# A change to a kernel

A Trainium2 kernel in raw Bass. Each change is traced through the code before it is run; then its result is given, and at the end why.

## The inputs

From the reference program:

~~~python
kernel_name = 'mk_metaformer_d2_conv_nhwc256_r4_b4b6c2'
~~~

The reference program's inputs, by name, type and shape:

~~~text
x: float32 [4, 16, 16, 64]
L0_conv_in_w: float32 [64, 64]
L0_conv_in_b: float32 [64]
L0_conv_out_w: float32 [64, 64]
L0_conv_out_b: float32 [64]
L0_conv_off_w: float32 [64, 144]
L0_conv_off_b: float32 [144]
L0_conv_mask_w: float32 [64, 72]
L0_conv_mask_b: float32 [72]
L0_conv_dw_k: float32 [64, 1, 3, 3]
L0_conv_bn_g: float32 [64]
L0_conv_bn_b: float32 [64]
L0_conv_bn_m: float32 [64]
L0_conv_bn_v: float32 [64]
L0_ffn_gate_w: float32 [64, 8]
L0_ffn_gate_b: float32 [8]
L0_ffn_W1: float32 [8, 64, 128]
L0_ffn_b1: float32 [8, 128]
L0_ffn_W2: float32 [8, 128, 64]
L0_ffn_b2: float32 [8, 64]
L1_conv_w_init: float32 [1, 1, 64, 64]
L1_conv_b_init: float32 [64]
L1_conv_w_off: float32 [4, 3, 3, 16, 18]
L1_conv_b_off: float32 [4, 18]
L1_conv_w_dw: float32 [4, 3, 3, 1, 144]
L1_conv_b_dw: float32 [4, 144]
L1_conv_w_pw: float32 [4, 1, 1, 144, 16]
L1_conv_b_pw: float32 [4, 16]
L1_ffn_gate_w: float32 [64, 8]
L1_ffn_gate_b: float32 [8]
L1_ffn_w1: float32 [8, 64, 256]
L1_ffn_b1: float32 [8, 256]
L1_ffn_w2: float32 [8, 256, 64]
L1_ffn_b2: float32 [8, 64]
~~~

## The kernel

This version passes the check below. Parts that the changes do not touch are left out, as marked.

~~~python
from contextlib import ExitStack
import concourse.bass as bass
from concourse import mybir
# ... lines 4 to 10 stand in the diff
B, H, W, C = 4, 16, 16, 64
P = 128
J = B * H * W // P
HC = J
HJ = J // 2
K = 9
G0, C0 = 8, 8
G1, C1 = 4, 16
GP0, GP1 = G0 * K, G1 * K
K1 = K + 1
# ... lines 21 to 38 stand in the diff
        t, off = t[0], t[1] + off
    pitch = 1
    for s in t.shape[1:]:
        pitch *= s
    return bass.AP(tensor=t, offset=p0 * pitch + off,
                   ap=[[dims[0][0] * pitch, dims[0][1]]] + [list(d) for d in dims[1:]])
def program(nc, a, out):
    ctx = ExitStack()
    with ctx:
        def sb(name, *shape, dt=F32):
            return ctx.enter_context(nc.sbuf_tensor(name, list(shape), dt))
        sems = {}
        def sem(name):
            if name not in sems:
                sems[name] = ctx.enter_context(nc.semaphore(name))
            return sems[name]
        def scratch(name, reach):
# ... lines 56 to 68 stand in the diff
        x3 = x1
        xn = sb("xn", P, J, 2, C)
        xT = sb("xT", P, J, P)
# ... lines 72 to 75 left out
        mhalf = sb("mhalf", P, J)
        ident = sb("ident", P, P)
        tri = sb("tri", P, P)
        img = sb("img", P, J, C)
        zero = sb("zero", P, 1058)
# ... lines 81 to 99 left out
        both = sb("both", P, C)
# ... lines 101 to 104 left out
        w_i1 = sb("w_i1", P, 2, C)
        w_of = sb("w_of", P, 2, 54)
        w_ob = sb("w_ob", P, 2, 3, 72)
        b_of = sb("b_of", 72, 1)
        w_ta = sb("w_ta", P, G1 * (K + C1 + 1))
        w_tb = sb("w_tb", P, K + C1 + 1)
# ... lines 111 to 114 left out
        b_tb = sb("b_tb", C + 1, C)
        ones = sb("ones", P, P)
# ... lines 117 to 125 stand in the diff
        t2 = sb("t2", P, J, E)
        oh1 = sb("oh1", P, J, E)
        oh2 = sb("oh2", P, J, E)
        ex = sb("ex", P, J, E)
        cw = sb("cw", P, J, E)
        m1 = sb("m1", P, J)
        m2 = sb("m2", P, J)
        den = sb("den", P, J)
        cum = sb("cum", P, J, E)
        total1 = sb("total1", P, E)
        cw_parts = sb("cw_parts", P, J, P, dt=BF16)
        cw_rest = sb("cw_rest", P, J, E)
# ... lines 138 to 152 stand in the diff
        cpad, dwc, x1T, cpad1 = (cm, 0), (cm, 2 * NP0), (o_tok, 0), (cm, 0)
        ox = sb("ox", P, J * GP0)
# ... lines 155 to 160 left out
        BIG = 19760
        big = sb("big", P, BIG)
# ... lines 163 to 172 left out
        def bigv(off, *dims, p=P):
            return V(big, 0, off, [[1, p], *dims])
# ... lines 175 to 177 left out
        AW = TY + D0 * J * GP0
        A_PITCH = N0 * J * G0
        PR = AW + POOL_ROWS * A_PITCH
        assert PR + 512 * PR_SLOTS <= BIG
        AD = N1 * SLAB1
        T1 = AD + 9 * J * GP1
        SM = T1 + 3 * J * 2 * GP1
        SM9 = SM + J * G1 * P
# ... lines 186 to 196 stand in the diff
        def pad_image(copy, n):
            for hf in range(2):
                for b in range(B):
                    last = copy(V(cpad1, C * hf, b * NP0 + (W + 2) * (1 - hf) + 1 + HJ * n,
# ... lines 201 to 203 left out
        def sample_product(eng, i, d, slot):
            ci, py = divmod(i, 3)
            dy, dx = divmod(d, 3)
            j0 = NJ * ci
            if d in S_DVE:
                weights = bank(0, 0, P, [1, 3 * NJ * G1], [0, C1], off=(ci % 2 * 3 + d) * K * NJ * G1 + py * 3 * NJ * G1)
            else:
                weights = bigv(AD + d * J * GP1 + py * 3 * J * G1 + j0 * G1, [J * G1, 3], [1, NJ * G1], [0, C1])
# ... lines 212 to 214 left out
        def dve_weights(eng, ci):
            part = [J * G1, K], [1, NJ * G1]
# ... lines 217 to 228 left out
        def slab_product(eng, w, dst):
            wx, wy = divmod(w, N0)
            if w in POOL_W:
                table = bigv(AW + wx * A_PITCH + wy * J * G0, [1, J * G0], [0, C0])
            else:
                table = bank(wx, 0, P, [1, J * G0], [0, C0], off=wy * J * G0)
# ... lines 235 to 238 left out
        def _(sp):
            def load(dst, name, s="wts"):
                sp.dma_start(dst, a[name]).then_inc(sem(s), 16)
            sp.dma_start(x0[:, :, :], a["x"].rearrange("b (r q) w c -> (b r q w) c", r=H)
                         .rearrange("(p j) c -> p j c", j=J)).then_inc(sem("x_in"), 16)
            for hf in range(2):
                sp.dma_start(w_dc[C * hf:C * hf + C, :], a["dc"]).then_inc(sem("w_conv0"), 16)
            load(w_in[:, :], "w_in", "w_proj0")
            for hf in range(2):
                sp.dma_start(w_om[C * hf:C * hf + C, :], a["om"]).then_inc(sem("w_offm"), 16)
            sp.dma_start(b_om[:, :], V2(a["omb"], [[0, P], [1, 3 * GP0]])).then_inc(sem("w_offm"), 16)
            sp.wait_ge(sem("zero_set"), 1)
# ... lines 251 to 258 stand in the diff
            sp.wait_ge(sem("pads_zero"), 1)
            load(w_10[:, :], "w_10", "w_ffn0")
            load(b_10[:, :], "b_10", "w_ffn0")
            load(w_20[:, :], "w_20", "w_ffn0")
# ... lines 263 to 291 left out
            def general_loads(tag):
                wd = W + 2 * RB
                flag = sp.value_load(flagi[0:1, tag:tag + 1], min_val=0, max_val=1)
                with sp.If(flag > 0):
# ... lines 296 to 299 left out
                    for b in range(B):
                        dst = V2(wide, [[wd * C, H], [HC * C, 2], [1, HC * C]],
                                 off=((b * (H + 2 * RB) + RB) * wd + RB) * C)
                        sp.dma_start(dst, img[32 * b:32 * b + 32, :, :]).then_inc(sem(f"wide_img{tag}"), 16)
                    sp.wait_ge(sem(f"wide_img{tag}"), 16 * B)
                    with sp.Fori(1, NB + 1) as i:
                        sp.wait_ge(sem(f"fslab_used{tag}"), i)
                        for b in range(B):
                            rows = wide.ap()[b, bass.ds(i - 1, H), :, :].rearrange("r w c -> r (w c)")
# ... lines 309 to 312 left out
                with sp.Else():
                    sp.nop()
            sp.wait_ge(sem("pad_zeroed"), 32)
# ... lines 316 to 324 stand in the diff
            image_out(pad1, R1, "img1", "pad1_stored")
# ... lines 326 to 337 stand in the diff
                             x0[:, cols, :]).then_inc(sem("stored"), 16)
            sp.wait_ge(sem("stored"), 16 * len(LAST))
        @block.gpsimd
        def _(pool):
            gp = nc.gpsimd
            n = [0]
            def step(ins):
                n[0] += 1
                ins.then_inc(sem("pool_step"), 1)
                pool.wait_ge(sem("pool_step"), n[0])
            gp.memset(mhalf[:, :], -0.5).then_inc(sem("mhalf"), 1)
            gp.memset(V(cpad, 0, 0, [[1, P], [1, 2 * NP0]]), 0.0).then_inc(sem("cpad_zero"), 1)
            step(gp.memset(ident[:, :], 0.0))
            gp.affine_select(out=ident[:, :], in_=ident[:, :], compare_op=ALU.not_equal, fill=1.0, base=0,
                             pattern=[[-1, P]], channel_multiplier=1).then_inc(sem("ident"), 1)
            gp.memset(zero[:, :], 0.0).then_inc(sem("zero_set"), 1)
            def inv_std(k):
                columns = slice(HJ, J) if k % 2 == 0 else slice(0, HJ)
                pool.wait_ge(sem("mhalf"), 1)
                pool.wait_ge(sem("var"), k)
                gp.tensor_tensor(rstd[:, columns], veps[:, columns], mhalf[:, columns], ALU.pow
                                 ).then_inc(sem("rstd"), 1)
            inv_std(1)
# ... lines 361 to 367 stand in the diff
                last = gp.memset(cval[:, k:k + 1], float(WIN0 - k))
            last.then_inc(sem("cval"), 1)
            pool.wait_ge(sem("slab0"), 128)
            for i, w in enumerate(POOL_W):
# ... lines 372 to 375 left out
                slab_product(gp, w, pool_slot(i, [C0, J * G0], [1, C0])).then_inc(sem("pool_pr0"), 1)
            gp.tensor_copy(ident_bf[:, :], ident[:, :]).then_inc(sem("ident_bf"), 1)
# ... lines 378 to 383 stand in the diff
            step(gp.tensor_tensor(b_rest[:, :], b_20[:, :], b_parts[:, 0, :], ALU.subtract))
            step(gp.tensor_copy(b_parts[:, 1, :], b_rest[:, :]))
            step(gp.tensor_tensor(b_rest[:, :], b_rest[:, :], b_parts[:, 1, :], ALU.subtract))
# ... lines 387 to 390 left out
            gp.iota(pidx[:, 0:1], [[0, 1]], base=0, channel_multiplier=1).then_inc(sem("pidx"), 1)
# ... lines 392 to 399 stand in the diff
                        allow_small_or_imprecise_dtypes=True)
            gp.iota(V(base1, 0, J * GP1, [[1, P], [3 * J * G1, 3], [1, 3 * J * G1]]), [[1, 3], [0, 3 * J * G1]],
                    base=-1, channel_multiplier=0, allow_small_or_imprecise_dtypes=True).then_inc(sem("pidx"), 1)
            gp.memset(ones[:, :], 1.0)
            step(gp.memset(tri[:, :], 1.0))
            gp.affine_select(out=tri[:, :], in_=tri[:, :], compare_op=ALU.is_gt, fill=0.0, base=0,
                             pattern=[[1, P]], channel_multiplier=-1).then_inc(sem("tri"), 1)
# ... lines 407 to 415 left out
            gp.memset(big1e4[:, 2, :], 0.0).then_inc(sem("limits"), 1)
# ... lines 417 to 425 left out
            gp.tensor_tensor(V(w_ua, 0, 0, [[1, P], [K * C1, G1], [C1, K], [1, C1]]),
                             V(w_ta, 0, 0, [[1, P], [K, G1], [1, K], [0, C1]]),
                             V(w_ta, 0, PW, [[1, P], [C1, G1], [0, K], [1, C1]]), ALU.mult).then_inc(sem("w_u"), 1)
            gp.tensor_tensor(V(b_ta, 0, 0, [[1, P], [C1, G1], [1, C1]]), V(w_ta, 0, PW, [[1, P], [C1, G1], [1, C1]]),
                             V(w_ta, 0, BD, [[1, P], [1, G1], [0, C1]]), ALU.mult).then_inc(sem("w_u"), 1)
# ... lines 431 to 433 left out
            for hf in range(NJ):
                step(gp.tensor_tensor(V(w_ub, C * hf, hf * G1 * K * C1, [[1, C], [K * C1, G1], [C1, K], [1, C1]]),
                                      V(w_pg, C * hf, 0, [[1, C], [C1, G1], [0, K], [1, C1]]),
# ... lines 437 to 442 stand in the diff
            gp.tensor_scalar(ml[:, :], val1[:, :], -1.0, None, ALU.mult).then_inc(sem("neg_val1"), 1)
            pool.wait_ge(sem("slab1"), 128)
            k = 0
            for i in range(N_ITEMS):
                for d in S_POOL:
# ... lines 448 to 452 left out
                    sample_product(gp, i, d, k % POOL_SLOTS).then_inc(sem("s_pool"), 1)
# ... lines 454 to 480 stand in the diff
            copy_T(1)
# ... lines 482 to 488 stand in the diff
                          V(dwc, 0, 0, [[1, P], [288, 2], [18, 16], [1, 16]]), ACT.Silu,
                          bias=bn[:, 3:4], scale=bn[:, 2:3]).then_inc(sem("x1T"), 1)
# ... lines 491 to 493 left out
            def distance(src, k):
                nonlocal n_abs
                sc.activation(abx[:, :], src[:, :], ACT.Abs, bias=cval[:, k:k + 1]).then_inc(sem("abx"), 1)
                n_abs += 1
                act.wait_ge(sem("abx"), n_abs)
            def tent_x(k):
# ... lines 500 to 503 left out
                sc.activation(x_tent, abx[:, :], ACT.Relu, bias=1.0, scale=-1.0).then_inc(sem("tentx"), 1)
# ... lines 505 to 512 left out
            for k in range(D0):
# ... lines 514 to 521 left out
                if k == 1:
                    sc.activation(fx[:, :], ox[:, :], ACT.Abs).then_inc(sem("off_abs"), 1)
                    sc.activation(fy[:, :], oy[:, :], ACT.Abs).then_inc(sem("off_abs"), 1)
            act.wait_ge(sem("a_ps"), len(A_ORDER))
            for k in range(D0 - 1, POOL_ROWS):
                sc.copy(bigv(AW + k * A_PITCH, [1, A_PITCH]), bank(k, 0, P, [1, A_PITCH])).then_inc(sem("row_copied"), 1)
# ... lines 528 to 531 left out
            for u in range(2 * E):
                act.wait_ge(sem("h0_ps"), u + 1)
                sc.activation(bigv(u * 512, [1, 512]), bank(u % 4, 0, F0, [1, 512]), ACT.Gelu,
# ... lines 535 to 541 stand in the diff
                if hf == 0:
                    copy_T(4, [0])
            act.wait_ge(sem("imgT_ps"), 1)
            pad_image(sc.copy, 0).then_inc(sem("cpad1"), 1)
            copy_T(4, [1])
            act.wait_ge(sem("img1_ps"), 2)
            sc.copy(V(img, 0, 0, [[1, P], [256, 2], [1, 256]]), bank(2, 0, P, [512, 2], [1, 256])).then_inc(sem("img1"), 1)
# ... lines 549 to 554 left out
            sc.activation(loc1[:, :], u1[:, :], ACT.Abs).then_inc(sem("tent1"), 1)
            act.wait_ge(sem("tent1"), 1)
            sc.activation(loc1[:, :], loc1[:, :], ACT.Relu, bias=1.0, scale=-1.0).then_inc(sem("tent1"), 1)
            for ci in range(NC):
                for n in range(NJ):
                    j = NJ * ci + n
                    act.wait_ge(sem("st_ps"), (NJ + 1) * ci + n + 1)
                    sc.copy(bigv(ST + j * G1 * P, [1, G1 * P]), bank(T_BANK(j), 0, P, [1, G1 * P])).then_inc(sem("st"), 1)
                act.wait_ge(sem("st_ps"), (NJ + 1) * (ci + 1))
                sc.copy(bigv(STB + ci * P, [1, P]), bank(3, 0, P, [1, P])).then_inc(sem("st"), 1)
# ... lines 565 to 589 stand in the diff
            def keep_clock(n, free_bank):
                for _ in range(n):
                    mm(bank(free_bank, 0, P, [1, 512]), ident[:, :], zero[:, 0:512], start=True, stop=True)
            def transposes(k, src, ready, done_before, halves=range(2), m=C):
                pe.wait_ge(sem("ident"), 1)
                for h in halves:
                    pe.wait_ge(sem(ready), 2 * done_before + h + 1)
                    for j in range(HJ * h, HJ * h + HJ):
                        last = tr(bank(h, 0, m, [1, P], off=(j % HJ) * P), src(j), ident[:, :])
                    last.then_inc(sem("xT_ps"), 1)
            def normalised(j):
                return xn[:, j, 0, :]
            def project(w, first_bank, width, done, k, slot=C):
                for j in range(J):
                    if j % HJ == 0:
                        pe.wait_ge(sem("xT"), 2 * k - 1 + j // HJ)
                    last = mm(bank(first_bank + j // HJ, 0, P, [1, width], off=(j % HJ) * slot), xT[0:C + 1, j, :], w,
                              start=True, stop=True)
                    if j % HJ == HJ - 1:
                        last.then_inc(sem(done), 1)
# ... lines 610 to 667 left out
                    pe.wait_ge(sem("xT"), 5 + j // HJ)
                last = mm(bank(4, 0, P, [1, E], off=j * E), bigv(XT2 + j * P, [1, P], p=C), w_g0[0:C, :],
                          start=True, stop=True)
            last.then_inc(sem("gate_ps"), 2)
# ... lines 672 to 688 left out
            def output_pair(k):
                hf, i = divmod(k, E // 2)
                pe.wait_ge(sem("hw"), 2 * k + 2)
                for n in range(2):
                    e = 2 * i + n
                    last = mm(bank(4 + hf, C * n, C * n + C, [1, 512]), w_20[:, C * e:C * e + C],
                              bigv((2 * k + n) * 512, [1, 512]), start=(i == 0 and n == 1), stop=(i == E // 2 - 1),
                              skip_group_check=True)
# ... lines 697 to 705 left out
                hidden_pair(k)
# ... lines 707 to 717 stand in the diff
            biases(0)
# ... lines 719 to 727 left out
                    pe.wait_ge(sem("both"), 1)
# ... lines 729 to 733 left out
                pe.wait_ge(sem("xT"), 7 + n)
                mm(bank(4 + n, 0, P, [1, 512]), w_i1[:, :, :], xT[:, 4 * n:4 * n + 4, :], start=True, stop=True
                   ).then_inc(sem("imgT_ps"), 1)
            pe.wait_ge(sem("w_i1"), 32)
# ... lines 738 to 743 left out
            pe.wait_ge(sem("w_u"), 3)
            pe.wait_ge(sem("w_dp"), 64)
            pe.wait_ge(sem("tri"), 1)
# ... lines 747 to 833 left out
            for ky in (1, 0, 2):
                mm(bank(0, 0, P, [1, J * C]), ident[:, :] if ky == 1 else w_shift[:, SHIFTS.index((ky, 0)), :],
                   bigv(UE + 3 * C1 + ky * C1, [3 * C1, J], [UW, G1], [1, C1]), start=(ky == 1), stop=False,
                   skip_group_check=True)
            for n, (ky, dh) in enumerate(s for s in SHIFTS if s[1]):
                slot, j = (0, J - 1) if dh > 0 else (J + 1, 0)
                last = mm(bank(0, 0, P, [1, C], off=j * C), w_shift[:, SHIFTS.index((ky, dh)), :],
                          bigv(UE + slot * 3 * C1 + ky * C1, [UW, G1], [1, C1]), start=False, stop=(n == 5),
# ... lines 842 to 884 stand in the diff
            n = [0]
            def step(ins):
                n[0] += 1
                ins.then_inc(sem("dve_step"), 1)
                dve.wait_ge(sem("dve_step"), n[0])
# ... lines 890 to 902 left out
                last.then_inc(sem("xn"), 1)
            def layernorm(k, src, eps, dup, before=None):
                for h in range(2):
                    if before is not None:
                        before(h)
                    moments(src, range(HJ * h, HJ * h + HJ))
                    inverse_std(slice(HJ * h, HJ * h + HJ), eps)
                for h in range(2):
                    dve.wait_ge(sem("rstd"), 2 * k - 1 + h)
                    normalise(src, dup, range(HJ * h, HJ * h + HJ))
# ... lines 913 to 924 left out
            dve.wait_ge(sem("xT"), 2)
# ... lines 926 to 1078 left out
            for h in range(2):
                v.tensor_tensor(V(o_tok, 0, 256 * h, [[1, P], [C0, HJ * G0], [1, C0]]),
                                V(ring, 0, SUM0 + 256 * h, [[1, P], [C0, HJ * G0], [1, C0]]),
                                V(r64, 0, HJ * G0 * h, [[1, P], [1, HJ * G0], [0, C0]]), ALU.mult
                                ).then_inc(sem("o_tok"), 1)
            def je(t):
# ... lines 1085 to 1095 stand in the diff
            step(last)
            def residual1(h):
                dve.wait_ge(sem("x1_ps"), h + 1)
                cols = slice(HJ * h, HJ * h + HJ)
                step(v.tensor_tensor(x1[:, cols, :], x0[:, cols, :], bank(2 + h, 0, P, [1, 256]), ALU.add))
            layernorm(2, x1, 1e-5, 2, residual1)
            dve.wait_ge(sem("gate_ps"), 2)
            step(v.tensor_tensor(je(lg), bank(4, 0, P, [E, J], [1, E]), V(b_g0, 0, 0, [[1, P], [0, J], [1, E]]), ALU.add))
            first_of_max(lg, m1, oh1)
            v.tensor_tensor(je(lgw), je(lg), bc(m1), ALU.subtract).then_inc(sem("gate_in"), 1)
# ... lines 1106 to 1119 left out
            v.tensor_copy(cw_parts[:, :, 2 * E:3 * E], je(cw_rest)).then_inc(sem("cw"), 1)
# ... lines 1121 to 1281 left out
            v.tensor_copy(bigv(UE + 2 * UW, [UW, 2], [1, UW]), bank(6, 0, P, [512, 2], [1, UW])).then_inc(sem("u_sb"), 1)
            def residual3(h):
# ... lines 1284 to 1344 stand in the diff
                v.tensor_scalar(masks[1], ys, -BIGV, None, ALU.is_lt)
                step(v.tensor_tensor(masks[2], ys, ys, ALU.not_equal))
# ... lines 1347 to 1352 stand in the diff
    return bass.AP(tensor=t, offset=off, ap=[list(d) for d in dims])
# ... lines 1354 to 1358 left out
A_SLOTS = 3
# ... lines 1360 to 1366 left out
DVE_SUMS = [i for i in range(len(POOL_W)) if i not in LATE_TO_PE]
# ... lines 1368 to 1376 left out
def POOL_FREED(i):
    if i in LATE_TO_PE:
# ... lines 1379 to 1388 stand in the diff
NJ = 2
NC = J // NJ
# ... lines 1391 to 1393 left out
POOL_SLOTS = 8
# ... lines 1395 to 1406 left out
    return sum(len(S_POOL) for n in range(i))
def S_DVE_TO_PE(i):
    return sum(S_DVE_PE(n) for n in range(i))
# ... lines 1410 to 1413 left out
    return sum(len(S_PE(n)) for n in range(i))
# ... lines 1415 to 1423 left out
    return sum(len(S_ADDS(n)) for n in range(i))
# ... lines 1425 to 1428 left out
    return "s_add", S_ADDS_BY(i) + S_ADDS(i).index(("pool", k)) + 1
# ... lines 1430 to 1436 stand in the diff
    from concourse.bass_utils import run_bass_kernel_spmd as _run
    i = {k: np.asarray(v) for k, v in inputs.items()}
    def rows(*parts):
        return np.concatenate(parts, axis=0)
# ... lines 1441 to 1445 left out
    b_of = i["L1_conv_b_off"].reshape(G1, K, 2).transpose(2, 1, 0).reshape(72, 1)
# ... lines 1447 to 1449 left out
    w_ta = np.concatenate([t[:8].reshape(P, -1) for t in (w_dw, w_pw, b_dw)], axis=1)
    w_tb = np.concatenate([np.moveaxis(t[8], 1, 0).reshape(C, -1) for t in (w_dw, w_pw, b_dw)], axis=1)
    data = {
# ... lines 1453 to 1464 left out
        "w_i1": rows(i["L1_conv_w_init"].reshape(C, C), i["L1_conv_b_init"][None]),
        "w_of_a": w_of[:P], "w_of_b": w_of[P:],
        "b_of": b_of,
# ... lines 1468 to 1476 stand in the diff
    for name in INPUTS:
        v = np.ascontiguousarray(data[name])
# ... lines 1479 to 1484 left out
~~~

## The check

Each version is built for the chip and then run in the instruction-level simulator with its race detector on. The run must end, and the outputs must be finite and agree with the reference within bounds. A version can fail by a data race, a semaphore race, a deadlock, NaN or inf, wrong values, a read of memory that it has not written, or a refusal by the build. The simulator fills memory that was never written with NaN and refuses most reads of bytes that still belong to an earlier tile.

## Change 1, to the kernel above

~~~diff
--- before.py
+++ after.py
@@ -4,7 +4,6 @@
 F32 = mybir.dt.float32
 I32 = mybir.dt.int32
 BF16 = mybir.dt.bfloat16
-U32 = mybir.dt.uint32
 ALU = mybir.AluOpType
 ACT = mybir.ActivationFunctionType
 AX = mybir.AxisListType
@@ -21,18 +20,16 @@
 E, F0, F1 = 8, 128, 256
 T = B * H * W
 CAP = -(-5 * B * H * W // (4 * E))
-SLOTS = E * CAP
-ST_N = SLOTS // P
-QE = CAP // ST_N
 WIN0 = 2
 R0 = 1 + WIN0
 R1 = 2
 D0, D1 = 2 * WIN0 + 1, 3
 N0, N1 = 2 * R0 + 1, 2 * R1 + 1
-HB = -(-2 * E // 3)
 RB = 15
 NB = 2 * RB + 1
 NPART = 3
+BROWS = 32 * (NPART - 1) + E
+YP_SLOTS = 4
 BIGV = 3.4028234663852886e38
 def V(t, p0, off, dims):
     if isinstance(t, tuple):
@@ -56,13 +53,11 @@
             return nc.dram_tensor(name, [B, H + 2 * reach, W + 2 * reach, C], F32)
         pad0, pad1 = scratch("pad0", R0), scratch("pad1", R1)
         wide = scratch("wide", RB)
-        slots_in = nc.dram_tensor("slots_in", [SLOTS + T, C], F32)
-        slots_out = nc.dram_tensor("slots_out", [SLOTS, C], F32)
         ps = ctx.enter_context(nc.psum_tensor("ps", [P, 8, 512], F32))
         def bank(i, p0, p1, *dims, off=0):
             return V(ps, p0, 512 * i + off, [[1, p1 - p0], *dims])
-        def cwT_bank(j0=0, nj=J):
-            return ps[:, 7, :].bitcast(BF16)[:, j0 * P:(j0 + nj) * P]
+        def cwT_bank(i, j0=0, nj=J, p=P):
+            return ps[0:p, i, :].bitcast(BF16)[:, j0 * P:(j0 + nj) * P]
         x0 = sb("x0", P, J, C)
         x1 = sb("x1", P, J, C)
         x2 = sb("x2", P, J, C)
@@ -117,9 +112,12 @@
         w_shift = sb("w_shift", P, 9, P)
         s_mask = sb("s_mask", P, 8)
         w_g1 = sb("w_g1", C + 1, E)
-        w_11 = sb("w_11", P, E * F1)
-        w_21 = sb("w_21", P, 2 * E, C)
-        b_21 = sb("b_21", C, E)
+        b_g1 = sb("b_g1", P, E)
+        w_11 = sb("w_11", P, E // 2, F1)
+        w_21 = sb("w_21", P, 2, E * C)
+        b_1 = sb("b_1", BROWS, F1 + C)
+        b1_parts = sb("b1_parts", BROWS, F1 + C, dt=BF16)
+        oh_parts = sb("oh_parts", P, J, BROWS, dt=BF16)
         lg = sb("lg", P, J, E)
         lgw = sb("lgw", P, J, E)
         t1 = sb("t1", P, J, E)
@@ -138,15 +136,13 @@
         cwT = sb("cwT", P, J, P, dt=BF16)
         ident_bf = sb("ident_bf", P, P, dt=BF16)
         pick = sb("pick", P, E, P, dt=BF16)
+        pick_half = sb("pick_half", E, E * C, dt=BF16)
         pick8 = sb("pick8", P, E)
         ysum = o_tok
-        trash = sb("trash", P, J)
-        slot = sb("slot", P, J)
+        warm = sb("warm", P, 1)
         posf = sb("posf", P, J)
         lost = sb("lost", P, J)
         wtok = sb("wtok", P, J)
-        idx_in = sb("idx_in", P, J, dt=U32)
-        idx_out = sb("idx_out", P, J, dt=U32)
         big1e4 = sb("big1e4", P, 3, 1)
         NP0 = (H + 2) * (W + 2)
         cm = sb("cm", P, B * NP0)
@@ -186,11 +182,12 @@
         ST = SM9 + J * C
         STB = ST + J * G1 * P
         UE = STB + J // 2 * P
-        XS, XST = 0, ST_N * C
-        HS = XST + SLOTS
-        YT = HS + 2 * E * CAP
-        YS = YT + SLOTS
-        YG = YS + ST_N * C
+        XN2 = 0
+        XM = XN2 + J * P
+        H1 = XM + E * 512
+        YP = H1 + 2 * J * P
+        BW = YP + YP_SLOTS * 512
+        assert BW + J * C <= BIG
         Y0, XT2 = 2 * E * 512, 2 * E * 512 + 2 * 512
         assert UE + G1 * UW <= BIG, UE + G1 * UW
         block = ctx.enter_context(nc.Block())
@@ -251,8 +248,6 @@
             for pad, reach in ((pad0, R0), (pad1, R1)):
                 n = B * (H + 2 * reach) * (W + 2 * reach) * C // P
                 sp.dma_start(V2(pad, [[n, P], [1, n]]), zero[:, 0:n]).then_inc(sem("pad_zeroed"), 16)
-            sp.dma_start(V2(slots_in, [[ST_N * C, P], [1, ST_N * C]]), zero[:, 0:ST_N * C]
-                         ).then_inc(sem("slots_zeroed"), 16)
             load(w_out[:, :], "w_out", "w_o0")
             load(w_g0[:, :], "w_g0", "w_ffn0")
             sp.dma_start(b_g0[:, :], V2(a["w_g0"], [[0, P], [1, E]], off=C * E)).then_inc(sem("w_ffn0"), 16)
@@ -316,9 +311,11 @@
             image_out(pad0, R0, "img0", "pad0_stored")
             slabs_in(pad0, R0, "pad0_stored", "slab0")
             load(w_g1[:, :], "w_g1", "w_ffn1")
-            load(w_11[0:C + 1, :], "w_11", "w_ffn1")
+            sp.dma_start(b_g1[:, :], V2(a["w_g1"], [[0, P], [1, E]], off=C * E)).then_inc(sem("w_ffn1"), 16)
+            load(w_11[:, :, :], "w_11", "w_ffn1")
             sp.dma_start(w_21[:, :, :], a["w_21"].rearrange("(t q) n -> q t n", q=P)).then_inc(sem("w_ffn1"), 16)
-            load(b_21[:, :], "b_21", "w_ffn1")
+            for part in range(NPART):
+                load(b_1[32 * part:32 * part + E, :], "b_1", "w_ffn1")
             sp.wait_ge(sem("flag0"), 1)
             general_loads(0)
             sp.wait_ge(sem("img1"), 1)
@@ -326,12 +323,6 @@
             slabs_in(pad1, R1, "pad1_stored", "slab1")
             sp.wait_ge(sem("flag1"), 1)
             general_loads(1)
-            sp.wait_ge(sem("scattered"), 16 * J)
-            sp.dma_start(bigv(XS, [1, ST_N * C]), V2(slots_in, [[ST_N * C, P], [1, ST_N * C]])
-                         ).then_inc(sem("slots_loaded"), 16)
-            sp.wait_ge(sem("ys"), 2)
-            sp.dma_start(V2(slots_out, [[ST_N * C, P], [1, ST_N * C]]), bigv(YS, [1, ST_N * C])
-                         ).then_inc(sem("slots_stored"), 16)
             for h, cols in enumerate(LAST):
                 sp.wait_ge(sem("x4"), h + 1)
                 sp.dma_start(out.rearrange("b r w c -> (b r w) c").rearrange("(p j) c -> p j c", j=J)[:, cols, :],
@@ -361,7 +352,7 @@
             inv_std(2)
             pool.wait_ge(sem("bnv"), 1)
             gp.tensor_tensor(bn[:, 1:2], bn[:, 0:1], mhalf[:, 0:1], ALU.pow).then_inc(sem("bnr"), 1)
-            for weights in (w_i1[:, :, :], w_11[:, :], cw_parts[:, :, :]):
+            for weights in (w_i1[:, :, :], cw_parts[:, :, :], oh_parts[:, :, :], b1_parts[:, :]):
                 last = gp.memset(weights, 0.0)
             last.then_inc(sem("pads_zero"), 1)
             for k in range(D0):
@@ -378,6 +369,7 @@
             gp.tensor_tensor(both[:, :], ident[:, 0:C], ident[:, C:2 * C], ALU.add).then_inc(sem("both"), 1)
             step(gp.tensor_tensor(pick8[:, :], ident[:, 0:E], ident[:, E:2 * E], ALU.add))
             step(gp.tensor_tensor(pick8[:, :], pick8[:, :], ident[:, 2 * E:3 * E], ALU.add))
+            gp.tensor_copy(pick_half[:, :], V(ident, 0, 0, [[1, E], [1, E], [0, C]])).then_inc(sem("pick"), 1)
             gp.tensor_copy(pick[:, :, :], V(pick8, 0, 0, [[1, P], [1, E], [0, P]])).then_inc(sem("pick"), 1)
             pool.wait_ge(sem("w_ffn0"), W_FFN0)
             step(gp.tensor_copy(b_parts[:, 0, :], b_20[:, :]))
@@ -392,8 +384,6 @@
             gp.iota(e4[:, :], [[1, G1]], base=0, channel_multiplier=0,
                     allow_small_or_imprecise_dtypes=True).then_inc(sem("pidx"), 1)
             pool.wait_ge(sem("table"), 1)
-            gp.iota(trash[:, :], [[1, J]], base=SLOTS, channel_multiplier=J,
-                    allow_small_or_imprecise_dtypes=True)
             for py in range(3):
                 gp.iota(V(base1, 0, py * 3 * J * G1, [[1, P], [J * G1, 3], [G1, J], [1, G1]]),
                         [[1, 3], [1, J], [0, G1]], base=-1, channel_multiplier=0,
@@ -437,6 +427,18 @@
                                       V(w_tb, C * hf, 0, [[1, C], [0, G1], [1, K], [0, C1]]), ALU.mult))
             gp.tensor_scalar(b_tb[0:C, :], w_pg[0:C, :], w_tb[0:C, K + C1:K + C1 + 1], None, ALU.mult
                              ).then_inc(sem("w_u"), 1)
+            pool.wait_ge(sem("w_ffn1"), W_FFN1)
+            pool.wait_ge(sem("w_u"), 3)
+            for part in range(NPART):
+                r = slice(32 * part, 32 * part + E)
+                for _ in range(part):
+                    step(gp.tensor_copy(b1_parts[r, :], b_1[r, :]))
+                    step(gp.tensor_tensor(b_1[r, :], b_1[r, :], b1_parts[r, :], ALU.subtract))
+                if part < NPART - 1:
+                    step(gp.tensor_copy(b1_parts[r, :], b_1[r, :]))
+                else:
+                    gp.tensor_copy(b1_parts[r, :], b_1[r, :]).then_inc(sem("b1_parts"), 1)
+            pool.wait_ge(sem("b1_parts"), 1)
             inv_std(5)
             inv_std(6)
             pool.wait_ge(sem("val1"), 1)
@@ -454,27 +456,22 @@
                     k += 1
             inv_std(7)
             inv_std(8)
-            pool.wait_ge(sem("slots_zeroed"), 16)
-            pool.wait_ge(sem("idx"), 1)
-            pool.wait_ge(sem("xn"), 8)
-            for j in range(J):
-                gp.indirect_dma_start(out=slots_in.ap(), out_offset=bass.IndirectOffsetOnAxis(
-                    ap=idx_in[:, j:j + 1], axis=0), in_=xn[:, j, 0, :], in_offset=None
-                ).then_inc(sem("scattered"), 16)
-            pool.wait_ge(sem("slots_stored"), 16)
-            pool.wait_ge(sem("idx"), 2)
-            for j in range(J):
-                gp.indirect_dma_start(out=bigv(YG + j * C, [1, C]), out_offset=None, in_=slots_out.ap(),
-                                      in_offset=bass.IndirectOffsetOnAxis(ap=idx_out[:, j:j + 1], axis=0)
-                                      ).then_inc(sem(f"gathered{sum(j >= part.stop for part in LAST)}"), 16)
+            for j in range(POOL_JOINS):
+                pool.wait_ge(sem("y_prod"), j + 1)
+                base = YP + 512 * (j % YP_SLOTS)
+                for half in (4 * C, 2 * C):
+                    step(gp.tensor_tensor(bigv(base, [1, half]), bigv(base, [1, half]), bigv(base + half, [1, half]), ALU.add))
+                gp.tensor_tensor(ysum[:, j, :], bigv(base, [1, C]), bigv(base + C, [1, C]), ALU.add
+                                 ).then_inc(sem("joined"), 1)
         @block.scalar
         def _(act):
             sc = nc.scalar
             def copy_T(k, halves=range(2)):
                 for h in halves:
                     act.wait_ge(sem("xT_ps"), 2 * k + h - 1)
-                    dst = xT[0:C, HJ * h:HJ * h + HJ, :] if k != 3 else bigv(XT2 + 512 * h, [1, 512])
-                    sc.copy(dst, bank(h, 0, C if k != 3 else P, [1, 512])).then_inc(sem("xT"), 1)
+                    twice = {3: XT2, 5: XN2}
+                    dst = bigv(twice[k] + 512 * h, [1, 512]) if k in twice else xT[0:C, HJ * h:HJ * h + HJ, :]
+                    sc.copy(dst, bank(h, 0, P if k in twice else C, [1, 512])).then_inc(sem("xT"), 1)
             def gate_exp(k):
                 act.wait_ge(sem("gate_in"), k)
                 sc.activation(ex[:, :, :], lgw[:, :, :], ACT.Exp).then_inc(sem("gate_ex"), 1)
@@ -482,7 +479,7 @@
             act.wait_ge(sem("img0_ps"), 2)
             sc.copy(V(img, 0, 0, [[1, P], [256, 2], [1, 256]]), bank(2, 0, P, [512, 2], [1, 256])).then_inc(sem("img0"), 1)
             act.wait_ge(sem("mhalf"), 1)
-            sc.activation(trash[:, 0:1], mhalf[:, 0:1], ACT.Silu).then_inc(sem("table"), 1)
+            sc.activation(warm[:, 0:1], mhalf[:, 0:1], ACT.Silu).then_inc(sem("table"), 1)
             act.wait_ge(sem("bn"), 1)
             act.wait_ge(sem("dwc"), 1)
             sc.activation(V(x1T, 0, 0, [[1, P], [256, 2], [16, 16], [1, 16]]),
@@ -535,7 +532,7 @@
                               bias=b_10[:, u % E:u % E + 1]).then_inc(sem("h0"), 1)
                 if u == GELUS_FIRST - 1:
                     act.wait_ge(sem("cwT_ps"), 1)
-                    sc.copy(cwT[:, :, :], cwT_bank()).then_inc(sem("cwT"), 1)
+                    sc.copy(cwT[:, :, :], cwT_bank(7)).then_inc(sem("cwT"), 1)
             for hf in range(2):
                 act.wait_ge(sem("y0_ps"), hf + 1)
                 sc.copy(bigv(Y0 + 512 * hf, [1, 512]), bank(4 + hf, 0, P, [1, 512])).then_inc(sem("yT0"), 1)
@@ -565,25 +562,14 @@
             act.wait_ge(sem("u_ps"), 1)
             sc.copy(bigv(UE, [UW, 2], [1, UW]), bank(4, 0, P, [512, 2], [1, UW])).then_inc(sem("u_sb"), 1)
             copy_T(5)
+            act.wait_ge(sem("ohT_ps"), 1)
+            sc.copy(cwT[0:BROWS, :, :], cwT_bank(5, p=BROWS)).then_inc(sem("ohT"), 1)
             gate_exp(2)
-            act.wait_ge(sem("xs_ps"), 1)
-            sc.copy(bigv(XST, [1, 1024], p=C), bank(0, 0, C, [1, 1024])).then_inc(sem("xsT"), 1)
-            for n in range(HB):
-                if n % 2 == 0:
-                    act.wait_ge(sem("h1_ps"), n + 1)
-                    w = min(3, 2 * E - 3 * n) * CAP
-                    sc.activation(bigv(HS + n * 3 * CAP, [1, w]), bank(n, 0, P, [1, w]), ACT.Relu
-                                  ).then_inc(sem("h1_act"), 1)
-            act.wait_ge(sem("w_ffn1"), 64)
-            act.wait_ge(sem("yT_ps"), 2)
-            b, e0, ne = Y_GROUPS[1]
-            for e in range(e0, e0 + ne):
-                last = sc.activation(bigv(YT + e * QE, [P, ST_N], [1, QE], p=C),
-                                     bank(b, 0, C, [QE, ST_N], [1, QE], off=(e - e0) * CAP), ACT.Identity,
-                                     bias=b_21[:, e:e + 1])
-            last.then_inc(sem("yT"), 1)
-            act.wait_ge(sem("ys_ps"), 2)
-            sc.copy(bigv(YS + 8 * C, [1, (ST_N - 8) * C]), bank(4, 0, P, [1, (ST_N - 8) * C])).then_inc(sem("ys"), 1)
+            for n in range(4):
+                act.wait_ge(sem("h1_ps"), n + 1)
+                hf, f = divmod(n, 2)
+                sc.activation(bigv(H1 + f * J * P + 512 * hf, [1, 512]), bank(n, 0, P, [1, 512]), ACT.Relu
+                              ).then_inc(sem("h1"), 1)
         @block.tensor
         def _(pe):
             mm, tr = nc.tensor.matmul, nc.tensor.transpose
@@ -707,11 +693,11 @@
             pe.wait_ge(sem("cw"), 1)
             pe.wait_ge(sem("ident_bf"), 1)
             for j in range(J):
-                last = tr(cwT_bank(j, 1), cw_parts[:, j, :], ident_bf[:, :])
+                last = tr(cwT_bank(7, j, 1), cw_parts[:, j, :], ident_bf[:, :])
             last.then_inc(sem("cwT_ps"), 1)
             hidden_pair(3)
             pe.wait_ge(sem("cwT"), 1)
-            pe.wait_ge(sem("pick"), 1)
+            pe.wait_ge(sem("pick"), 2)
             pe.wait_ge(sem("b_parts"), 1)
             gates(0)
             gates(1)
@@ -842,43 +828,72 @@
                           skip_group_check=True)
             last.then_inc(sem("x3_ps"), 1)
             keep_clock(3, 4)
-            transposes(5, normalised, "xn", 3)
-            pe.wait_ge(sem("w_ffn1"), 64)
-            project(w_g1[:, :], 4, E, "gate_ps", 5, slot=E)
-            pe.wait_ge(sem("tri"), 1)
-            pe.wait_ge(sem("tot"), 1)
-            mm(bank(5, 0, P, [1, E]), tri[:, :], total1[:, :], start=True, stop=True).then_inc(sem("before"), 1)
-            pe.wait_ge(sem("scattered"), 16 * J)
-            keep_clock(2, 6)
-            pe.wait_ge(sem("slots_loaded"), 16)
-            for i in range(ST_N):
-                last = tr(bank(i // 4, 0, C, [1, P], off=(i % 4) * P), bigv(XS + i * C, [1, C]), ident[:, :])
-            last.then_inc(sem("xs_ps"), 1)
-            pe.wait_ge(sem("xsT"), 2)
-            pe.wait_ge(sem("xsT2"), 1)
-            for f in range(2 * E):
-                n = f // 3
-                last = mm(bank(n, 0, P, [1, CAP], off=(f % 3) * CAP), w_11[:, P * f:P * f + P],
-                          bigv(XST + (f // 2) * QE, [P, ST_N], [1, QE]), start=True, stop=True)
-                if f % 3 == 2 or f == 2 * E - 1:
-                    last.then_inc(sem("h1_ps"), 1)
-            for e in range(E):
-                n = (2 * e + 1) // 3
-                pe.wait_ge(sem("h1_act"), n // 2 + 1)
-                if n:
-                    pe.wait_ge(sem("h1_dve"), (n + 1) // 2)
+            transposes(5, lambda j: xn[:, j, :, :], "xn", 3, m=P)
+            pe.wait_ge(sem("w_ffn1"), W_FFN1)
+            for j in range(J):
+                if j % HJ == 0:
+                    pe.wait_ge(sem("xT"), 9 + j // HJ)
+                last = mm(bank(4, 0, P, [1, E], off=j * E), bigv(XN2 + j * P, [1, P], p=C), w_g1[0:C, :],
+                          start=True, stop=True)
+            last.then_inc(sem("gate_ps"), 2)
+            keep_clock(2, 7)
+            def expert_masks(u):
+                hf, i = divmod(u, E // 2)
+                if u >= 2:
+                    pe.wait_ge(sem("x_masked"), u - 1)
+                if u < 2:
+                    for j in range(HJ):
+                        for n in range(2):
+                            last = mm(bank(6 + u, C * n, C * n + C, [1, P], off=j * P),
+                                      V(oh_parts, 0, j * BROWS + 2 * i + n, [[1, P], [0, C]]), ident_bf[:, :],
+                                      start=True, stop=True)
+                else:
+                    pe.wait_ge(sem("ohT"), 1)
+                    last = mm(bank(6 + u % 2, 0, P, [1, 512]), pick_half[:, i * P:i * P + P],
+                              cwT[0:E, HJ * hf:HJ * hf + HJ, :], start=True, stop=True)
+                last.then_inc(sem("mask_ps"), 1)
+            def chosen_hidden(u):
+                hf, i = divmod(u, E // 2)
+                pe.wait_ge(sem("x_masked"), u + 1)
                 for f in range(2):
-                    last = mm(bank(Y_GROUPS[e // 3][0], 0, C, [1, CAP], off=(e % 3) * CAP), w_21[:, 2 * e + f, :],
-                              bigv(HS + (2 * e + f) * CAP, [1, CAP]), start=(f == 0), stop=(f == 1),
-                              skip_group_check=True)
-                if e in (2, 5, 7):
-                    last.then_inc(sem("yT_ps"), 1)
-            pe.wait_ge(sem("yT"), 3)
-            for i in range(ST_N):
-                last = tr(bank(3 + i // 8, 0, P, [1, C], off=(i % 8) * C), bigv(YT + i * P, [1, P], p=C),
-                          ident[0:C, 0:C])
-                if i in (7, ST_N - 1):
-                    last.then_inc(sem("ys_ps"), 1)
+                    mm(bank(2 * hf + f, 0, P, [1, 512]), w_11[:, i, P * f:P * f + P], bigv(XM + 512 * u, [1, 512]),
+                       start=(i == 0), stop=False, skip_group_check=True)
+            def chosen_bias(hf):
+                pe.wait_ge(sem("ohT"), 1)
+                for f in range(2):
+                    mm(bank(2 * hf + f, 0, P, [1, 512]), b1_parts[:, P * f:P * f + P], cwT[0:BROWS, HJ * hf:HJ * hf + HJ, :],
+                       start=False, stop=True, skip_group_check=True).then_inc(sem("h1_ps"), 1)
+            pe.wait_ge(sem("oh_bf"), 1)
+            expert_masks(0)
+            expert_masks(1)
+            pe.wait_ge(sem("oh_bf"), 2)
+            for j in range(J):
+                last = tr(cwT_bank(5, j, 1, BROWS), oh_parts[:, j, :], ident_bf[:, :])
+            last.then_inc(sem("ohT_ps"), 1)
+            for u in range(E):
+                if u + 2 < E:
+                    expert_masks(u + 2)
+                chosen_hidden(u)
+                if u == 1:
+                    pe.wait_ge(sem("tot"), 1)
+                    mm(bank(4, 0, P, [1, E], off=J * E), tri[:, :], total1[:, :], start=True, stop=True
+                       ).then_inc(sem("before"), 1)
+                if u == HJ - 1:
+                    pe.wait_ge(sem("b1_parts"), 1)
+                    chosen_bias(0)
+                    for j in range(J):
+                        last = mm(bank(5, 0, P, [1, C], off=j * C), cwT[0:BROWS, j, :], b1_parts[:, F1:F1 + C],
+                                  start=True, stop=True)
+                    last.then_inc(sem("b2_ps"), 1)
+            chosen_bias(1)
+            for j in range(J):
+                pe.wait_ge(sem("h1"), 2 * (j // HJ) + 2)
+                if j >= len(Y_BANKS):
+                    pe.wait_ge(sem("y_prod"), j - len(Y_BANKS) + 1)
+                for f in range(2):
+                    last = mm(bank(Y_BANKS[j % len(Y_BANKS)], 0, P, [1, E * C]), bigv(H1 + f * J * P + j * P, [1, P]),
+                              w_21[:, f, :], start=(f == 0), stop=(f == 1))
+                last.then_inc(sem("y_ps"), 1)
         @block.vector
         def _(dve):
             v = nc.vector
@@ -1085,11 +1100,13 @@
                 return t[:, :, :]
             def bc(t):
                 return V(t, 0, 0, [[1, P], [1, J], [0, E]])
-            def first_of_max(src, m, dst):
+            def first_of_max(src, m, dst, early=None):
                 step(v.tensor_reduce(m[:, :], je(src), AX.X, ALU.max))
                 step(v.tensor_tensor(je(t1), je(src), bc(m), ALU.is_equal))
                 step(v.tensor_tensor(je(t1), je(t1), je(jneg), ALU.mult))
                 step(v.tensor_reduce(den[:, :], je(t1), AX.X, ALU.max))
+                if early is not None:
+                    v.tensor_tensor(early, je(t1), bc(den), ALU.is_equal).then_inc(sem("oh_bf"), 1)
                 step(v.tensor_tensor(je(dst), je(t1), bc(den), ALU.is_equal))
             for e in range(E):
                 last = v.memset(jneg[:, :, e:e + 1], float(E - e))
@@ -1284,61 +1301,51 @@
                 dve.wait_ge(sem("x3_ps"), 1)
                 cols = slice(HJ * h, HJ * h + HJ)
                 step(v.tensor_tensor(x3[:, cols, :], x2[:, cols, :], bank(0, 0, P, [1, 256], off=256 * h), ALU.add))
-            layernorm(4, x3, 1e-5, 1, residual3)
+            layernorm(4, x3, 1e-5, 2, residual3)
             dve.wait_ge(sem("gate_ps"), 4)
-            step(v.tensor_copy(V(lg, 0, 0, [[1, P], [HJ * E, 2], [1, HJ * E]]), bank(4, 0, P, [512, 2], [1, HJ * E])))
-            first_of_max(lg, m1, oh1)
+            step(v.tensor_tensor(je(lg), bank(4, 0, P, [E, J], [1, E]), V(b_g1, 0, 0, [[1, P], [0, J], [1, E]]), ALU.add))
+            first_of_max(lg, m1, oh1, oh_parts[:, :, 0:E])
             v.tensor_tensor(je(lgw), je(lg), bc(m1), ALU.subtract).then_inc(sem("gate_in"), 1)
+            dve.wait_ge(sem("oh_bf"), 1)
+            v.tensor_copy(V(oh_parts, 0, 32, [[1, P], [BROWS, J], [32, 2], [1, E]]),
+                          V(oh1, 0, 0, [[1, P], [E, J], [0, 2], [1, E]])).then_inc(sem("oh_bf"), 1)
+            def mask_inputs(u):
+                dve.wait_ge(sem("mask_ps"), u + 1)
+                v.tensor_tensor(bigv(XM + 512 * u, [1, 512]), bigv(XN2 + 512 * (u // HJ), [1, 512]),
+                                bank(6 + u % 2, 0, P, [1, 512]), ALU.mult).then_inc(sem("x_masked"), 1)
+            dve.wait_ge(sem("xT"), 10)
+            mask_inputs(0)
             v.tensor_reduce(total1[:, :], V(oh1, 0, 0, [[1, P], [1, E], [E, J]]), AX.X, ALU.add).then_inc(sem("tot"), 1)
+            for u in range(1, E):
+                mask_inputs(u)
             step(v.tensor_copy(cum[:, 0, :], oh1[:, 0, :]))
             for j in range(1, J):
                 step(v.tensor_tensor(cum[:, j, :], cum[:, j - 1, :], oh1[:, j, :], ALU.add))
             dve.wait_ge(sem("before"), 1)
-            step(v.tensor_tensor(je(t2), je(cum), bank(5, 0, P, [0, J], [1, E]), ALU.add))
+            step(v.tensor_tensor(je(t2), je(cum), bank(4, 0, P, [0, J], [1, E], off=J * E), ALU.add))
             step(v.tensor_tensor(je(t2), je(t2), je(oh1), ALU.mult))
             step(v.tensor_reduce(posf[:, :], je(t2), AX.X, ALU.add))
-            step(v.tensor_scalar(slot[:, :], den[:, :], -float(CAP), float(E * CAP - 1), ALU.mult, ALU.add))
-            step(v.scalar_tensor_tensor(slot[:, :], posf[:, :], float(CAP), slot[:, :], ALU.min, ALU.add))
-            step(v.tensor_scalar(lost[:, :], posf[:, :], float(CAP), None, ALU.is_gt))
-            step(v.tensor_tensor(posf[:, :], trash[:, :], slot[:, :], ALU.subtract))
-            step(v.tensor_tensor(posf[:, :], posf[:, :], lost[:, :], ALU.mult))
-            step(v.tensor_tensor(posf[:, :], posf[:, :], slot[:, :], ALU.add))
-            v.tensor_copy(idx_in[:, :], posf[:, :]).then_inc(sem("idx"), 1)
-            v.tensor_copy(idx_out[:, :], slot[:, :]).then_inc(sem("idx"), 1)
-            step(v.tensor_scalar(lost[:, :], lost[:, :], -1.0, 1.0, ALU.mult, ALU.add))
+            step(v.tensor_scalar(lost[:, :], posf[:, :], float(CAP), None, ALU.is_le))
             dve.wait_ge(sem("gate_ex"), 2)
             step(v.tensor_reduce(den[:, :], je(ex), AX.X, ALU.add))
             step(v.reciprocal(m2[:, :], den[:, :]))
             step(v.tensor_tensor(wtok[:, :], lost[:, :], m2[:, :], ALU.mult))
-            v.memset(V(big, C, XST, [[1, C], [1, SLOTS]]), 0.0).then_inc(sem("xsT_zero"), 1)
-            dve.wait_ge(sem("xsT_zero"), 1)
-            v.memset(V(big, C, XST, [[1, 1], [1, SLOTS]]), 1.0).then_inc(sem("xsT"), 1)
-            dve.wait_ge(sem("xs_ps"), 1)
-            v.tensor_copy(bigv(XST + 1024, [1, SLOTS - 1024], p=C), bank(2, 0, C, [1, SLOTS - 1024])
-                          ).then_inc(sem("xsT2"), 1)
-            for nb in range(HB):
-                if nb % 2:
-                    dve.wait_ge(sem("h1_ps"), nb + 1)
-                    w = min(3, 2 * E - 3 * nb) * CAP
-                    v.tensor_scalar(bigv(HS + nb * 3 * CAP, [1, w]), bank(nb, 0, P, [1, w]), 0.0, None, ALU.max
-                                    ).then_inc(sem("h1_dve"), 1)
-            dve.wait_ge(sem("w_ffn1"), 64)
-            for g in (0, 2):
-                dve.wait_ge(sem("yT_ps"), g + 1)
-                b, e0, ne = Y_GROUPS[g]
-                for e in range(e0, e0 + ne):
-                    last = v.tensor_scalar(bigv(YT + e * QE, [P, ST_N], [1, QE], p=C),
-                                           bank(b, 0, C, [QE, ST_N], [1, QE], off=(e - e0) * CAP),
-                                           b_21[:, e:e + 1], None, ALU.add)
-                last.then_inc(sem("yT"), 1)
-            dve.wait_ge(sem("ys_ps"), 1)
-            v.tensor_copy(bigv(YS, [1, 8 * C]), bank(3, 0, P, [1, 8 * C])).then_inc(sem("ys"), 1)
-            dve.wait_ge(sem("limits"), 1)
-            for h, cols in enumerate(LAST):
+            step(v.tensor_tensor(je(cw), je(oh1), bc(wtok), ALU.mult))
+            dve.wait_ge(sem("b2_ps"), 1)
+            step(v.tensor_tensor(bigv(BW, [C, J], [1, C]), bank(5, 0, P, [C, J], [1, C]),
+                                 V(wtok, 0, 0, [[1, P], [1, J], [0, C]]), ALU.mult))
+            def weigh(j):
+                dve.wait_ge(sem("y_ps"), j + 1)
+                if j >= YP_SLOTS:
+                    dve.wait_ge(sem("joined"), min(j - YP_SLOTS + 1, POOL_JOINS))
+                v.tensor_tensor(bigv(YP + 512 * (j % YP_SLOTS), [C, E], [1, C]),
+                                bank(Y_BANKS[j % len(Y_BANKS)], 0, P, [C, E], [1, C]),
+                                V(cw, 0, j * E, [[1, P], [1, E], [0, C]]), ALU.mult).then_inc(sem("y_prod"), 1)
+            def finish(cols):
                 j0, nj = cols.start, cols.stop - cols.start
-                dve.wait_ge(sem(f"gathered{h}"), 16 * nj)
-                step(v.tensor_tensor(ysum[:, cols, :], bigv(YG + j0 * C, [C, nj], [1, C]),
-                                     V(wtok, 0, j0, [[1, P], [1, nj], [0, C]]), ALU.mult))
+                if j0 < POOL_JOINS:
+                    dve.wait_ge(sem("joined"), cols.stop)
+                step(v.tensor_tensor(ysum[:, cols, :], ysum[:, cols, :], bigv(BW + j0 * C, [C, nj], [1, C]), ALU.add))
                 ys = V(ysum, 0, j0 * C, [[1, P], [1, nj * C]])
                 masks = [nmask[:, (i * J + j0) * C:(i * J + j0 + nj) * C] for i in range(3)]
                 v.tensor_scalar(masks[0], ys, BIGV, None, ALU.is_gt)
@@ -1347,6 +1354,15 @@
                 for i, mask in enumerate(masks):
                     step(v.copy_predicated(ys, mask, V(big1e4, 0, i, [[1, P], [0, nj * C]])))
                 v.tensor_tensor(x0[:, cols, :], x3[:, cols, :], ysum[:, cols, :], ALU.add).then_inc(sem("x4"), 1)
+            dve.wait_ge(sem("limits"), 1)
+            for j in range(J):
+                weigh(j)
+                if j >= POOL_JOINS:
+                    dve.wait_ge(sem("y_prod"), j + 1)
+                    step(v.tensor_reduce(ysum[:, j, :], bigv(YP + 512 * (j % YP_SLOTS), [1, C], [C, E]), AX.X, ALU.add))
+                for cols, at in zip(LAST, FINISH_AT):
+                    if at == j:
+                        finish(cols)
 def V2(t, dims, off=0):
     if isinstance(t, bass.AP):
         return bass.AP(tensor=t.tensor, offset=t.offset + off, ap=[list(d) for d in dims])
@@ -1379,10 +1395,13 @@
         return "acc0", PE_SUMS.index(("pool", i)) + 1
     return "v_sum", max(DVE_SUMS.index(i), 1)
 DVE_TENTS = 2
-Y_GROUPS = ((6, 0, 3), (0, 3, 3), (1, 6, 2))
-LAST = (slice(0, 5), slice(5, J))
+LAST = (slice(0, 2), slice(2, 4), slice(4, 6), slice(6, J))
+FINISH_AT = (3, 5, 6, 7)
+POOL_JOINS = 6
+Y_BANKS = (6, 7, 0, 1)
 SUM0, OWN0 = 4 * 512, 5 * 512
 W_FFN0 = 16 * 6
+W_FFN1 = 16 * 7
 GELUS_FIRST = 5
 def TAPS(kt):
     return 2 if kt < 4 else 1
@@ -1430,7 +1449,7 @@
 SHIFTS = tuple((ky, dh) for dh in (0, 1, -1) for ky in range(3) if (ky, dh) != (1, 0))
 SHIFT_MASK = (0, 1, 4, 2, 5, 6, 3, 7)
 INPUTS = ["x", "dc", "w_in", "om", "omb", "w_out", "w_g0", "w_10", "b_10", "w_20", "b_20", "w_i1", "w_of_a", "w_of_b",
-          "b_of", "w_ta", "w_tb", "b_pw", "w_g1", "w_11", "w_21", "b_21"]
+          "b_of", "w_ta", "w_tb", "b_pw", "w_g1", "w_11", "w_21", "b_1"]
 def kernel(**inputs):
     import numpy as np
     import concourse.bacc as _bacc
@@ -1468,9 +1487,9 @@
         "w_ta": w_ta, "w_tb": w_tb,
         "b_pw": i["L1_conv_b_pw"].reshape(1, C),
         "w_g1": rows(i["L1_ffn_gate_w"], i["L1_ffn_gate_b"][None]),
-        "w_11": rows(i["L1_ffn_w1"].transpose(1, 0, 2).reshape(C, E * F1), i["L1_ffn_b1"].reshape(1, E * F1)),
-        "w_21": i["L1_ffn_w2"].reshape(E * F1, C),
-        "b_21": i["L1_ffn_b2"].T,
+        "w_11": i["L1_ffn_w1"].reshape(E // 2, 2, C, F1).transpose(1, 2, 0, 3).reshape(2 * C, E // 2 * F1),
+        "w_21": i["L1_ffn_w2"].transpose(1, 0, 2).reshape(F1, E * C),
+        "b_1": np.concatenate([i["L1_ffn_b1"], i["L1_ffn_b2"]], axis=1),
     }
     nc = _bacc.Bacc("TRN2", target_bir_lowering=False, num_devices=1)
     arrays, aps = {}, {}
~~~

### Trace

1. Hunks in order.
- U32, SLOTS, ST_N, QE and HB go. BROWS = 32*2+8 = 72 and YP_SLOTS = 4 arrive.
- DRAM `slots_in`/`slots_out` go. `cwT_bank` takes a bank and a partition count.
- SBUF: `b_g1`, `w_11` [128,4,256], `w_21` [128,2,512], `b_1`, `b1_parts`, `oh_parts`, `pick_half`, `warm`. `trash`, `slot` and the index tiles go.
- `big` offsets: XN2, XM, H1, YP, BW.
- SP: seven `w_ffn1` loads; slot DMAs removed.
- Pool: memset list, `pick_half`, bias split, join loop.
- ACT: `copy_T(5)` to XN2, `ohT`, four Relu.
- PE: masks, hidden, bias, y. DVE: gate, masks, weights, finish. Host: weight layouts.

2. Space. Per partition, `w_11` shrinks by 4096 B. The larger additions are `b_1` 1280, `b1_parts` 640, `oh_parts` 1152, `pick_half` 1024 and `b_g1` 32, 4128 B together. The dropped small tiles return more than 100 B, so growth is about nil. In `big`: XN2 0..1024, XM 1024..5120, H1 5120..7168, YP 7168..9216, BW 9216..9728, below 19760 and disjoint.

3. Could `big` still have readers when ACT writes XN2? ACT waits `xT_ps`, PE waits `xn`, and DVE's layernorm waits `rstd` 7 and 8, which Pool issues after its sample products. PE's own reads of UE end before `x3_ps`, which `residual3` waits on. The reuse is ordered.

4. Weight loads. `w_g1`, `b_g1`, `w_11`, `w_21` and three `b_1` make 7*16 = 112 = W_FFN1, so both waits need the full count. DVE reads `b_g1` after `gate_ps` 4, which PE raises after its 112 wait. Host `w_11` places expert 2i+n at partition 64n+c, slot i; `w_21` becomes [F1, E*C], with row t*128+q in half t. The `w_11` load pairs a 3-D destination with a 2-D source of equal element count; the `wide` image DMA already pairs shapes of different form.

5. Memsets. `oh_parts` and `b1_parts` are cleared before `pads_zero`; SP waits it before the last four `w_ffn0` loads, and Pool waits `w_ffn0` before its later work. Do DVE writes of `oh_parts` come after? DVE waits `rstd` 8, raised by Pool later still. Yes.

6. Bias split on Pool: part 0 copies; part 1 copies, subtracts, copies; part 2 does two subtractions and copies with `b1_parts`. All but the last carry `step`, and the last is waited on. Rows 0..7, 32..39 and 64..71 hold high, middle and low terms; the rows between are zero, not NaN, in `b1_parts`. The matmul never reads `b_1` itself.

7. `pick` now gets two increments and PE waits 2. `pick_half[e, 64e'+c]` is 1 where e = e'. Its source `ident` was already read by Pool above.

8. Transposes 5 write banks 0 and 1 with m=128 from the duplicated `xn`; both halves of `x3` have been evacuated, as `layernorm` runs `before(h)` twice before normalising. ACT gives `xT` 9 and 10; PE waits 9 + j//4. `gate_ps` goes 2 to 4, and DVE waits 4. Bank 4 holds columns 0..63, matching the read `[E, J]`.

9. `first_of_max`: the early op writes `oh_parts` columns 0..7 and raises `oh_bf` to 1 while reading `t1` and `den`. Is `den` overwritten too soon? Its next write follows `dve.wait_ge(sem("oh_bf"), 1)`. The second write covers columns 32..39 and 64..71, up to 71 < 72, and raises `oh_bf` to 2. PE reads only columns 0..7 after 1, then all 72 after 2. The bytes are disjoint.

10. Masks. u=0: bank 6, experts 0 and 1 at output partitions 0 and 64, both among the legal starts of the Trainium skill's TensorE page. u=1: bank 7, experts 2 and 3. Every `start=True` clears bits but not data, by the PSUM page, so the four column blocks survive. The step-0 stationary is bf16 against bf16 `ident_bf`. u=2 waits `x_masked` 1 (bank 6 read) and `ohT`; u=7 waits `x_masked` 6 (mask 5, bank 7). At u=4, hf=1 and i=0, and DVE reads XN2+512.

11. `ohT`: eight bf16 transposes fill 1024*2 = 2048 B of bank 5, rows 0..71. ACT copies to `cwT[0:72]`; earlier `cwT` readers on PE precede `ohT_ps`. PE rewrites bank 5 for `b2_ps` only after its `ohT` wait.

12. Is there a cycle? PE at u=0 waits `x_masked` 1 and `ohT`. DVE needs only `mask_ps` 1 and `xT` 10; ACT needs `ohT_ps`, already issued. At u=1 PE waits `tot`, which DVE issues right after mask 0. DVE waits `before` only after mask 7, and the last masks need nothing of that wait. The chain moves.

13. `before` goes to bank 4 at column 64. DVE's read of bank 4 carried a `step` before `tot`, so no collision; bytes 0..63 are no longer needed.

14. Hidden: banks 0,1 for hf 0 and 2,3 for hf 1; i=0 starts and the K=72 bias stops with `h1_ps`, 1..4 in bank order. Banks 0,1 were copied out by `xT` 10. ACT writes H1 + 1024f + 512hf, and PE reads H1 + 1024f + 128j: equal addresses.

15. y on PE: j=0,1 use banks 6,7, free at `x_masked` 8 from `chosen_hidden(7)`; j=2,3 use banks 0,1, free at `h1` 2; j=4 waits `h1` 4 and `y_prod` 1; j=7 waits `y_prod` 4. Each bank's last reader is covered.

16. Weighing: j=4 rewrites slot 0 after `joined` 1; j=7 rewrites slot 3 after `joined` 4. Pool adds 256 and 128 columns, stepped, then 64 columns, raising `joined`. Tokens 6 and 7 are reduced on DVE after `y_prod` 7 and 8. `finish` runs at j=3,5,6,7, needing `joined` 2, 4, 6 and none. `joined` 6 needs `y_prod` 6, already issued. `x4` reaches 4 and `stored` 64.

17. Values: the mask is one-hot, so the hidden sum is the chosen expert's. `is_le` 160 now gives the keep factor, replacing 1 - lost; `cw` = oh1*keep/den and BW = b2*keep/den. A dropped token gives zero, as before. BW reads bank 5 after `b2_ps`, and a single PSUM input is used in each DVE op. Pool touches only SBUF here.

18. Nothing found fails. The riskiest access is the slot and bank reuse in the y loop, closed by `pe.wait_ge(sem("y_prod"), j - len(Y_BANKS) + 1)` and the `joined` wait in `weigh`. Left-out lines could still use a removed name, but none printed does. The forecast is a pass.

Verdict before the run: it passes the check (chance of passing: 84 in 100).

### Result

The version passed the check. It also gave the right result on a Trainium2 chip.

## Why change 1 passed

A near version failed with a data race:

~~~text
RaceCondition: Serialization hazard (Pool instruction with Q7 core 2 reading SBUF partitions 32-47 then Pool instruction with Q7 core 0 reading SBUF partitions 32-47): the earlier instruction is Pool instruction #96 and engine Pool is only synchronized with Pool instructions through #95 when the current instruction issues; two Q7 cores both reading, or both writing, the same 16 SBUF partitions at the same time can corrupt data and hang the Pool engine (seen on trn2 hardware). Make the Pool engine wait for the earlier instruction's completion before it issues the current one.
Earlier instruction:
[cut]
~~~

From that version to this one:

~~~diff
--- before.py
+++ after.py
@@ -429,4 +429,5 @@
                              ).then_inc(sem("w_u"), 1)
             pool.wait_ge(sem("w_ffn1"), W_FFN1)
+            pool.wait_ge(sem("w_u"), 3)
             for part in range(NPART):
                 r = slice(32 * part, 32 * part + E)
@@ -434,5 +435,9 @@
                     step(gp.tensor_copy(b1_parts[r, :], b_1[r, :]))
                     step(gp.tensor_tensor(b_1[r, :], b_1[r, :], b1_parts[r, :], ALU.subtract))
-                gp.tensor_copy(b1_parts[r, :], b_1[r, :]).then_inc(sem("b1_parts"), 1)
+                if part < NPART - 1:
+                    step(gp.tensor_copy(b1_parts[r, :], b_1[r, :]))
+                else:
+                    gp.tensor_copy(b1_parts[r, :], b_1[r, :]).then_inc(sem("b1_parts"), 1)
+            pool.wait_ge(sem("b1_parts"), 1)
             inv_std(5)
             inv_std(6)
@@ -875,5 +880,5 @@
                        ).then_inc(sem("before"), 1)
                 if u == HJ - 1:
-                    pe.wait_ge(sem("b1_parts"), NPART)
+                    pe.wait_ge(sem("b1_parts"), 1)
                     chosen_bias(0)
                     for j in range(J):
~~~

The place that could most easily have broken is the Pool bias split. `r = slice(32 * part, 32 * part + E)` starts its operands at partitions 0, 32 and 64. Cores are counted from an operand's start partition, so core 0 serves rows 32 to 39 in part 1 and rows 64 to 71 in part 2. The neighbouring instructions start at partition 0, and there cores 2 and 4 own those partitions.

The near version lacked `pool.wait_ge(sem("w_u"), 3)`. Its message has core 2 reading partitions 32-47 in Pool instruction #96, then core 0 reading the same partitions, with Pool synchronised only through #95. #96 is likely the `b_tb` `tensor_scalar`: it covers 64 partitions from 0, raises `w_u`, and directly follows stepped instructions. The later one is likely the first copy of part 1. The added wait needs all three `w_u` increments, the `b_tb` one included.

At the other end, `inv_std(5)` runs from partition 0, so its cores 2 and 4 reach the same rows. The stepped copies and `pool.wait_ge(sem("b1_parts"), 1)` finish every core 0 access first. That end failing alone is not run.

The rule, that two cores must not both read or both write the same 16 partitions at once, comes from the message. The Trainium skill's GPSIMD page adds that consecutive Pool instructions are no barrier between cores.

The trace in hindsight. Step 13 has a wrong unit: the gate logits in bank 4 fill fp32 columns 0..63, which are bytes 0..255, not "bytes 0..63"; the write at column 64 is still disjoint from them. Step 6 came nearest to the deciding place: "All but the last carry `step`, and the last is waited on". It used those waits for ordering of data and never counted cores from starts 32 and 64. It also left out `pool.wait_ge(sem("w_u"), 3)`, the line that separates the split from the `b_tb` instruction, so the pass was forecast without closing this risk. Step 18 placed the greatest risk in the y loop; its counts recompute correctly (`y_prod` 1 at j=4 and 4 at j=7, `joined` 1 and 4), and no near run tests them. Step 18's doubt about removed names in left-out lines is settled by the build, and step 4's doubt about the `w_11` load shape is settled too.

To carry over. When Pool instructions are added on a partition slice that starts above 0, count the Q7 cores from each operand's start and check for a completion wait against the Pool instructions before and after that start elsewhere and reach the same 16 partitions.
